# Top-2 expert stage: loads of the half tile's weights cut into pieces and issued ahead, plan table one entry longer, last tile's interleave moved

A Trainium2 kernel in raw Bass, reviewed for correctness before it was run.

## The reference

~~~python
import numpy as np
import jax
import jax.numpy as jnp
def _softmax(x, axis=-1):
    return jax.nn.softmax(x, axis=axis)
def _gelu(x):
    return jax.nn.gelu(x, approximate=True)
def _silu(x):
    return jax.nn.silu(x)
def _sigmoid(x):
    return jax.nn.sigmoid(x)
def _layernorm(x, axis=-1, eps=1e-05):
    m = jnp.mean(x, axis=axis, keepdims=True)
    v = jnp.var(x, axis=axis, keepdims=True)
    return (x - m) / jnp.sqrt(v + eps)
def _scatter_add(tgt, idx, src, axis=0):
    return tgt.at[idx].add(src)
def _segment_sum(src, seg, n):
    return jax.ops.segment_sum(src, seg, n)
kernel_name = 'mk_xattn_ffn_d2_seqx_r4_f62e88'
def setup_inputs(seed: int=0):
    np.random.seed(seed)
    _w = jnp.asarray
    def _rec_inputs():
        import jax
        import jax.numpy as jnp
        _rk = jax.random.key(seed)
        x = 7.22e-05 + 1 * jax.random.normal(jax.random.fold_in(_rk, 1), (4, 1024, 256), jnp.float32)
        _lenS = 1024 - jax.random.randint(jax.random.fold_in(_rk, 7), (4,), 0, max(1, 1024 // 4) + 1, jnp.int32)
        _lenS2 = 64 - jax.random.randint(jax.random.fold_in(_rk, 8), (4,), 0, max(1, 64 // 4) + 1, jnp.int32)
        _ctx_768P = jax.random.normal(jax.random.fold_in(_rk, 11), (4, 16, 192), jnp.float32)
        _ctx_768c = jax.random.dirichlet(jax.random.fold_in(_rk, 511), 0.3 * jnp.ones((16,), jnp.float32), (4, 64))
        _ctx_768t = jnp.einsum('bsk,bkd->bsd', _ctx_768c, _ctx_768P)
        _ctx_768t = _ctx_768t * jax.lax.rsqrt(jnp.mean(jnp.square(_ctx_768t)) + 1e-12) * 0.953939
        ctx_768 = -0.000191848 + 0.999787 * (_ctx_768t + 0.3 * jax.random.normal(jax.random.fold_in(_rk, 611), (4, 64, 192), jnp.float32))
        _validS = jnp.arange(1024)[None, :] < _lenS[:, None]
        _validS2 = jnp.arange(64)[None, :] < _lenS2[:, None]
        _causal = jnp.tril(jnp.ones((1024, 1024), dtype=bool))
        mask_BxS2_bk0 = jnp.logical_not(jnp.broadcast_to(_validS2[:, :], (4, 64)))
        return (x, ctx_768, mask_BxS2_bk0)
    x, ctx_768, mask_BxS2_bk0 = _rec_inputs()
    def _L0_xattn_setup():
        import jax, jax.numpy as jnp
        import numpy as np
        HEADS = 8
        DIM_HEAD = 64
        QUERY_DIM = 256
        CONTEXT_DIM = 192
        INNER = HEADS * DIM_HEAD
        key = jax.random.key(seed)
        ks = jax.random.split(key, 8)
        b, n, j = (4, 512, 512)
        x = jax.random.normal(ks[0], (b, n, QUERY_DIM), dtype=jnp.float32)
        context = jax.random.normal(ks[1], (b, j, CONTEXT_DIM), dtype=jnp.float32)
        mask = jax.random.randint(ks[2], (b, j), 0, 2).astype(jnp.bool_)
        W_q = jax.random.normal(ks[3], (QUERY_DIM, INNER), dtype=jnp.float32) / np.sqrt(QUERY_DIM)
        W_k = jax.random.normal(ks[4], (CONTEXT_DIM, INNER), dtype=jnp.float32) / np.sqrt(CONTEXT_DIM)
        W_v = jax.random.normal(ks[5], (CONTEXT_DIM, INNER), dtype=jnp.float32) / np.sqrt(CONTEXT_DIM)
        W_o = jax.random.normal(ks[6], (INNER, QUERY_DIM), dtype=jnp.float32) / np.sqrt(INNER)
        b_o = jax.random.normal(ks[7], (QUERY_DIM,), dtype=jnp.float32) * 0.01
        return {'x': x, 'context': context, 'mask': mask, 'W_q': W_q, 'W_k': W_k, 'W_v': W_v, 'W_o': W_o, 'b_o': b_o}
    _L0_xattn_all = _L0_xattn_setup()
    _L0_xattn_in = {k: v for k, v in _L0_xattn_all.items() if k in ('W_q', 'W_k', 'W_v', 'W_o', 'b_o')}
    del _L0_xattn_all
    def _L0_ffn_setup():
        import jax, jax.numpy as jnp
        import numpy as np
        N_EXPERTS = 8
        CAP_FACTOR = 1.25
        BATCH, SEQ, DMODEL, DFF = (4, 512, 256, 1024)
        key = jax.random.key(seed)
        k0, k1, k2, k3 = jax.random.split(key, 4)
        x = jax.random.normal(k0, (BATCH, SEQ, DMODEL), dtype=jnp.float32)
        Wr = jax.random.normal(k1, (DMODEL, N_EXPERTS), dtype=jnp.float32) * 0.02
        W1 = jax.random.normal(k2, (N_EXPERTS, DMODEL, DFF), dtype=jnp.float32) * 0.02
        W2 = jax.random.normal(k3, (N_EXPERTS, DFF, DMODEL), dtype=jnp.float32) * 0.02
        return {'x': x, 'Wr': Wr, 'W1': W1, 'W2': W2}
    _L0_ffn_all = _L0_ffn_setup()
    _L0_ffn_in = {k: v for k, v in _L0_ffn_all.items() if k in ('Wr', 'W1', 'W2')}
    del _L0_ffn_all
    def _L1_xattn_setup():
        import jax, jax.numpy as jnp
        import numpy as np
        HEADS = 16
        DIM_HEAD = 64
        QUERY_DIM = 256
        CONTEXT_DIM = 192
        INNER = HEADS * DIM_HEAD
        SCALE = DIM_HEAD ** (-0.5)
        key = jax.random.key(seed)
        ks = jax.random.split(key, 7)
        B, Sq, Skv = (4, 512, 512)
        x = jax.random.normal(ks[0], (B, Sq, QUERY_DIM), dtype=jnp.float32)
        context = jax.random.normal(ks[1], (B, Skv, CONTEXT_DIM), dtype=jnp.float32)
        w_q = jax.random.normal(ks[2], (QUERY_DIM, INNER), dtype=jnp.float32) / np.sqrt(QUERY_DIM)
        w_k = jax.random.normal(ks[3], (CONTEXT_DIM, INNER), dtype=jnp.float32) / np.sqrt(CONTEXT_DIM)
        w_v = jax.random.normal(ks[4], (CONTEXT_DIM, INNER), dtype=jnp.float32) / np.sqrt(CONTEXT_DIM)
        w_o = jax.random.normal(ks[5], (INNER, QUERY_DIM), dtype=jnp.float32) / np.sqrt(INNER)
        b_o = jax.random.normal(ks[6], (QUERY_DIM,), dtype=jnp.float32) * 0.02
        return {'x': x, 'context': context, 'w_q': w_q, 'w_k': w_k, 'w_v': w_v, 'w_o': w_o, 'b_o': b_o}
    _L1_xattn_all = _L1_xattn_setup()
    _L1_xattn_in = {k: v for k, v in _L1_xattn_all.items() if k in ('w_q', 'w_k', 'w_v', 'w_o', 'b_o')}
    del _L1_xattn_all
    def _L1_ffn_setup():
        import jax, jax.numpy as jnp
        import numpy as np
        B, S, H, I, E, K = (2, 512, 256, 512, 8, 2)
        key = jax.random.key(seed)
        k1, k2, k3, k4, k5 = jax.random.split(key, 5)
        scale_h = 1.0 / np.sqrt(H)
        scale_i = 1.0 / np.sqrt(I)
        return {'x': jax.random.normal(k1, (B, S, H), dtype=jnp.float32), 'Wg': jax.random.normal(k2, (H, E), dtype=jnp.float32) * scale_h, 'W11': jax.random.normal(k3, (E, H, I), dtype=jnp.float32) * scale_h, 'W12': jax.random.normal(k4, (E, H, I), dtype=jnp.float32) * scale_h, 'W2': jax.random.normal(k5, (E, I, H), dtype=jnp.float32) * scale_i}
    _L1_ffn_all = _L1_ffn_setup()
    _L1_ffn_in = {k: v for k, v in _L1_ffn_all.items() if k in ('Wg', 'W11', 'W12', 'W2')}
    del _L1_ffn_all
    return {'x': x, 'ctx_768': ctx_768, 'mask_BxS2_bk0': mask_BxS2_bk0, 'L0_xattn_W_q': _L0_xattn_in['W_q'], 'L0_xattn_W_k': _L0_xattn_in['W_k'], 'L0_xattn_W_v': _L0_xattn_in['W_v'], 'L0_xattn_W_o': _L0_xattn_in['W_o'], 'L0_xattn_b_o': _L0_xattn_in['b_o'], 'L0_ffn_Wr': _L0_ffn_in['Wr'], 'L0_ffn_W1': _L0_ffn_in['W1'], 'L0_ffn_W2': _L0_ffn_in['W2'], 'L1_xattn_w_q': _L1_xattn_in['w_q'], 'L1_xattn_w_k': _L1_xattn_in['w_k'], 'L1_xattn_w_v': _L1_xattn_in['w_v'], 'L1_xattn_w_o': _L1_xattn_in['w_o'], 'L1_xattn_b_o': _L1_xattn_in['b_o'], 'L1_ffn_Wg': _L1_ffn_in['Wg'], 'L1_ffn_W11': _L1_ffn_in['W11'], 'L1_ffn_W12': _L1_ffn_in['W12'], 'L1_ffn_W2': _L1_ffn_in['W2']}
def reference(x, ctx_768, mask_BxS2_bk0, L0_xattn_W_q, L0_xattn_W_k, L0_xattn_W_v, L0_xattn_W_o, L0_xattn_b_o, L0_ffn_Wr, L0_ffn_W1, L0_ffn_W2, L1_xattn_w_q, L1_xattn_w_k, L1_xattn_w_v, L1_xattn_w_o, L1_xattn_b_o, L1_ffn_Wg, L1_ffn_W11, L1_ffn_W12, L1_ffn_W2):
    import jax
    import jax.numpy as jnp
    def _L0_xattn_ref(x, context, mask, W_q, W_k, W_v, W_o, b_o):
        import jax, jax.numpy as jnp
        import numpy as np
        HEADS = 8
        DIM_HEAD = 64
        QUERY_DIM = 256
        CONTEXT_DIM = 192
        INNER = HEADS * DIM_HEAD
        b, n, _ = x.shape
        j = context.shape[1]
        scale = DIM_HEAD ** (-0.5)
        q = (x @ W_q).reshape(b, n, HEADS, DIM_HEAD)
        k = (context @ W_k).reshape(b, j, HEADS, DIM_HEAD)
        v = (context @ W_v).reshape(b, j, HEADS, DIM_HEAD)
        sim = jnp.einsum('bihd,bjhd->bhij', q, k) * scale
        max_neg = -jnp.finfo(sim.dtype).max
        sim = jnp.where(mask[:, None, None, :], sim, max_neg)
        attn = jax.nn.softmax(sim, axis=-1)
        out = jnp.einsum('bhij,bjhd->bihd', attn, v).reshape(b, n, INNER)
        return out @ W_o + b_o
    def _L0_ffn_ref(x, Wr, W1, W2):
        import jax, jax.numpy as jnp
        import numpy as np
        N_EXPERTS = 8
        CAP_FACTOR = 1.25
        BATCH, SEQ, DMODEL, DFF = (4, 512, 256, 1024)
        B, S, D = x.shape
        E = W1.shape[0]
        cap = int(CAP_FACTOR * B * S / E)
        t = x.reshape(-1, D)
        probs = jax.nn.softmax(t @ Wr, axis=-1)
        idx = jnp.argmax(probs, axis=-1)
        pmax = jnp.max(probs, axis=-1)
        onehot = jax.nn.one_hot(idx, E, dtype=jnp.int32)
        pos = jnp.sum(jnp.cumsum(onehot, axis=0) * onehot, axis=-1) - 1
        kept = pos < cap
        flat = idx * cap + jnp.minimum(pos, cap - 1)
        disp = jnp.zeros((E * cap, D), t.dtype).at[flat].add(t * kept[:, None].astype(t.dtype))
        ein = disp.reshape(E, cap, D)
        h = jax.nn.relu(jnp.einsum('ecd,edf->ecf', ein, W1))
        eout = jnp.einsum('ecf,efd->ecd', h, W2).reshape(E * cap, D)
        comb = jnp.where(kept[:, None], eout[flat], t)
        factor = jnp.where(kept, pmax, jnp.ones_like(pmax))
        out = (comb * factor[:, None]).reshape(B, S, D)
        return out
    def _L1_xattn_ref(x, context, w_q, w_k, w_v, w_o, b_o):
        import jax, jax.numpy as jnp
        import numpy as np
        HEADS = 16
        DIM_HEAD = 64
        QUERY_DIM = 256
        CONTEXT_DIM = 192
        INNER = HEADS * DIM_HEAD
        SCALE = DIM_HEAD ** (-0.5)
        B, Sq, _ = x.shape
        Skv = context.shape[1]
        q = (x @ w_q).reshape(B, Sq, HEADS, DIM_HEAD).transpose(0, 2, 1, 3)
        k = (context @ w_k).reshape(B, Skv, HEADS, DIM_HEAD).transpose(0, 2, 1, 3)
        v = (context @ w_v).reshape(B, Skv, HEADS, DIM_HEAD).transpose(0, 2, 1, 3)
        sim = jnp.einsum('bhid,bhjd->bhij', q, k) * SCALE
        attn = jax.nn.softmax(sim, axis=-1)
        out = jnp.einsum('bhij,bhjd->bhid', attn, v)
        out = out.transpose(0, 2, 1, 3).reshape(B, Sq, INNER)
        return out @ w_o + b_o
    def _L1_ffn_ref(x, Wg, W11, W12, W2):
        import jax, jax.numpy as jnp
        import numpy as np
        B, S, H, I, E, K = (2, 512, 256, 512, 8, 2)
        gate_scores = jax.nn.softmax(x @ Wg, axis=-1)
        topk_scores, topk_idx = jax.lax.top_k(gate_scores, K)
        topk_scores = topk_scores / (topk_scores.sum(-1, keepdims=True) + 1e-08)
        gate = jnp.einsum('bsh,ehi->bsei', x, W11)
        value = jnp.einsum('bsh,ehi->bsei', x, W12)
        fused = gate * jax.nn.sigmoid(gate) * value
        expert_out = jnp.einsum('bsei,eih->bseh', fused, W2)
        gathered = jnp.take_along_axis(expert_out, topk_idx[..., None], axis=2)
        out = jnp.sum(topk_scores[..., None] * gathered, axis=2)
        return out
    x = x + _L0_xattn_ref(_layernorm(x, axis=-1), ctx_768, mask_BxS2_bk0, L0_xattn_W_q, L0_xattn_W_k, L0_xattn_W_v, L0_xattn_W_o, L0_xattn_b_o)
    x = x + _L0_ffn_ref(_layernorm(x, axis=-1), L0_ffn_Wr, L0_ffn_W1, L0_ffn_W2)
    x = x + _L1_xattn_ref(_layernorm(x, axis=-1), ctx_768, L1_xattn_w_q, L1_xattn_w_k, L1_xattn_w_v, L1_xattn_w_o, L1_xattn_b_o)
    x = x + _L1_ffn_ref(_layernorm(x, axis=-1), L1_ffn_Wg, L1_ffn_W11, L1_ffn_W12, L1_ffn_W2)
    return x
_drawn_inputs = setup_inputs
def setup_inputs(seed=0):
    import zlib
    import numpy as np
    out = dict(_drawn_inputs(seed))
    spreads = {}
    factors = {}
    for name, (base, spread) in spreads.items():
        noise = np.random.default_rng([zlib.crc32(name.encode()), seed]).standard_normal(out[name].shape)
        drawn = base * np.exp(spread * noise) if base else spread * noise
        out[name] = jnp.asarray(drawn.astype(out[name].dtype))
    for name, factor in factors.items():
        out[name] = (out[name] * factor).astype(out[name].dtype)
    return out
~~~

## The kernel before

This version passed the check below.

Parts that the change does not touch are left out, as marked.

~~~python
from contextlib import ExitStack
import numpy as np
import concourse.bass as bass
import concourse.mybir as mybir
from concourse.alu_op_type import AluOpType as ALU
F32 = mybir.dt.float32
F32R = mybir.dt.float32r
BF16 = mybir.dt.bfloat16
I32 = mybir.dt.int32
U8 = mybir.dt.uint8
ACT = mybir.ActivationFunctionType
AX = mybir.AxisListType
P = 128
B, SEQ, D = 4, 1024, 256
TOK = B * SEQ
NT = TOK // P
KC = D // P
KEYS, CTX, DH = 64, 192, 64
CP = CTX // 2
E = 8
EPS = 1e-5
BIG = -3.3895313892515355e38
G = 4
CAP = int(1.25 * TOK / E)
F0 = 1024
D0_ROWS = E * CAP + TOK
F1 = 512
T1 = 256
ROOM = TOK + T1
IDLE_ROW = E * ROOM
D1_ROWS = IDLE_ROW + T1
NF, NH = 2 * TOK // T1, E - 1
NT1 = NF + NH
NP = NF + (NH + 1) // 2
META = 4
DW = D + META
def is_int(v):
    return isinstance(v, (int, np.integer))
def wait(eng, sem, value):
    if not is_int(value) or value > 0:
        eng.wait_ge(sem, value)
class Chain:
    def __init__(self, eng, sem, round_, n):
        self.eng, self.sem, self.base, self.n, self.j = eng, sem, round_ * n, n, 0
    def __call__(self, ins):
        self.j += 1
        ins.then_inc(self.sem, 1)
        self.eng.wait_ge(self.sem, self.base + self.j)
    def end(self):
        assert self.j == self.n, (self.j, self.n)
class Steps:
# ... lines 52 to 55 left out
    def more(self, n, hold=()):
        while n > 0 and self.steps:
            if isinstance(self.steps[0], tuple) and any(self.steps[0][0] is s for s in hold):
                return
            s = self.steps.pop(0)
# ... lines 61 to 70 left out
def counted(base):
    def need(eng, sem, value):
        if not is_int(value) or value > 0:
            eng.wait_ge(sem, base.get(sem, 0) + value)
    return need
class Program:
# ... lines 77 to 80 left out
    def sb(self, name, shape, dt=F32):
        return self.keep.enter_context(self.nc.sbuf_tensor(name, shape, dt))
    def at(self, kib, name, shape, dt=F32):
        size = int(np.prod(shape[1:])) * mybir.dt.size(dt)
        assert int(kib * 1024) % 32 == 0 and kib * 1024 + size <= ARENA * 1024, (name, kib, size)
        return self.nc.alloc_sbuf_tensor_at(name, shape, dt, offset=self.arena + int(kib * 1024))
    def sem(self, name):
        return self.nc.alloc_semaphore(name=name)
# ... lines 89 to 92 left out
ARENA = 172
HALF = 1 / 16
def constants(p, ins):
    p.arena = p.nc.sbuf_base + -p.nc.sbuf_base % 512
    pad = p.arena - (p.nc.sbuf_base + -p.nc.sbuf_base % 32)
    p.keep.enter_context(p.nc.sbuf_tensor("arena", [P, ARENA * 256 + pad // 4], F32))
# ... lines 99 to 107 left out
    p.iota_i = p.sb("iota_i", [P, NT], I32)
    p.tab = p.sb("tab", [P, 3, NT1], I32)
    p.own = p.sb("own", [P, NT1, 1])
    p.spare = p.sb("spare", [P, T1 // P, 1])
    p.shift = p.sb("shift", [P, T1 // P, 1])
# ... lines 113 to 116 left out
    p.psum = p.keep.enter_context(p.nc.psum_tensor("psum", [P, 8, 512], F32))
# ... lines 118 to 122 left out
    def loads(e):
        for q in range(4):
            t = slice(q * NT // 4, (q + 1) * NT // 4)
            e.dma_start(p.x[:, t, 0:D], ins["x"].rearrange("(t p) d -> p t d", p=P)[:, t, :]).then_inc(p.s_x[q], 16)
        e.wait_ge(p.s_zero, 1)
        for q in range(E):
# ... lines 129 to 131 left out
            e.dma_start(p.d0[r0:r0 + n, :].rearrange("(p r) d -> p (r d)", p=P),
                        p.zero[:, 0:n // P * D]).then_inc(p.s_zeroed, 16)
        e.dma_start(p.d1[IDLE_ROW:IDLE_ROW + T1, :].rearrange("(p r) d -> p (r d)", p=P),
                    p.zero[:, 0:T1 // P * DW]).then_inc(p.s_zeroed, 16)
        e.dma_start(p.out[TOK:TOK + T1, :].rearrange("(p r) d -> p (r d)", p=P),
# ... lines 137 to 147 left out
    def vector(e):
        e.memset(p.zero[:, :], 0.0).then_inc(p.s_zero, 1)
        for j in range(E):
            e.memset(p.expert8[:, :, j:j + 1], float(j)).then_inc(p.s_vec, 1)
            e.memset(p.first8[:, :, j:j + 1], float(E - j)).then_inc(p.s_vec, 1)
        e.wait_ge(p.s_sel, 3)
        e.tensor_copy(p.token[:, :], p.iota_i[:, :]).then_inc(p.s_vec, 1)
# ... lines 155 to 158 left out
ZEROED = 16 * (2 * E + 2)
# ... lines 160 to 162 left out
VECTOR = 2 * E + 1
def attention_setup(p, layer, ins, base, before):
    H = 8 if layer == 0 else 16
    PR, W, INNER = H // 2, H * KEYS, H * DH
    NB = W // 512
# ... lines 168 to 206 left out
    RING_M = 4
    N_BANK, RING_N = 4, 3
    UNITS = 2 * PR // 4
    KV_BANKS = (0, 1, 2, 3)
    KV_AT = {NT - 2: range(0, 3), NT - 1: range(3, 6), NT: range(6, 8), NT + 1: range(8, 9)}
    KV_AFTER = range(9, 2 * PR)
# ... lines 213 to 322 left out
    def vector(e):
        for j in range(E):
            e.memset(p.next[:, :, j:j + 1], float(j * (CAP if layer == 0 else ROOM))).then_inc(s_next, 1)
        if layer == 0:
            e.wait_ge(s_keep_u, 16)
# ... lines 328 to 379 left out
def attention(p, layer, ins, setup, base, before):
    ps = p.psum
    m_hi, m_lo, n_hi, n_lo, masked, wr = setup.m_hi, setup.m_lo, setup.n_hi, setup.n_lo, setup.masked, p.wr[layer]
    H = 8 if layer == 0 else 16
    CH = 1 if layer == 0 else 2
    RA = 5 if layer == 0 else 12
    NR = 18 if layer == 0 else 24
    PR, W = H // 2, H * KEYS
    NB = W // 512
    TC = T1 // P
    n = f"L{layer}_"
    GROUPS = [(a, a + G) for a in range(0, NT - 4 - 4 * layer, G)] + [(a, a + 2) for a in range(NT - 4 - 4 * layer, NT, 2)]
    FIRST, LAST = -8, NT + 5
    LAG = 10 if layer == 0 else 9
    RING = 12
# ... lines 395 to 446 left out
    S = p.both
# ... lines 448 to 458 left out
    S_BANK, T_BANK, O_BANK, X_BANK = 0, 4, 6, 7
    RANK0 = 256
    LOGITS = slice(RANK0 + (G + 1) * E, RANK0 + (G + 2) * E)
# ... lines 462 to 512 left out
    def tensor(e, ahead=None):
        e.wait_ge(p.s_sel, 3)
        for t in iters:
# ... lines 516 to 585 left out
            if g is not None:
                N = GROUPS[g][1] - GROUPS[g][0]
# ... lines 588 to 595 left out
                mm.then_inc(s_pos, 1)
    def scalar(e, ahead=None):
        for t in iters:
            if ok(t + 8) and t < -4:
# ... lines 600 to 681 left out
    def routing(e, g):
        a, b = GROUPS[g]
        N = b - a
        bc = [P, N, E]
        TT, TS, STT, RED = e.tensor_tensor, e.tensor_scalar, e.scalar_tensor_tensor, e.tensor_reduce
        v = lambda x: x[:, 0:N, :]
        wide = lambda x: x.to_broadcast(bc)
        l = lg[:, (g % 2) * G:(g % 2) * G + N, :]
        gs = slice(a, b)
        o1 = oh[:, 0:N, 0, :]
        top = v(f1) if layer == 0 else p.x[:, gs, D + 3:D + 4]
# ... lines 693 to 711 left out
        if layer == 0:
            steps += [lambda: TS(v(r4), top, -float(CAP), float((E + 1) * CAP), ALU.mult, ALU.add),
                      lambda: e.reciprocal(v(r2), v(r2))]
        else:
# ... lines 716 to 726 left out
        if layer == 0:
            own = own_row[:, gs, :]
            c1 = c12[:, 0:N, 0, :]
            steps += [lambda: TT(c1, v(pos), v(oh_b), ALU.mult),
                      lambda: RED(v(r3)[:, :, 0], c1, AX.X, ALU.add),
                      lambda: TT(v(r4), v(r3), v(r4), ALU.is_lt),
                      lambda: TT(v(r3), v(r3), own, ALU.subtract),
                      lambda: TT(v(r3), v(r3), v(r4), ALU.mult),
                      lambda: STT(v(r2), v(r2), -1.0, v(r4), ALU.add, ALU.mult),
                      lambda: TS(p.factor0[:, gs], v(r2)[:, :, 0], 1.0, None, ALU.add),
                      lambda: TT(p.row0[:, gs], v(r3)[:, :, 0], own[:, :, 0], ALU.add)]
        else:
            both = [P, N, CH, E]
# ... lines 740 to 743 left out
    def plan_constants(q):
        need(q, s_num, 1)
        q.tensor_copy(num[:, :, 0], num_i[:, :]).then_inc(s_pc, 1)
        need(q, s_pc, 1)
        q.tensor_scalar(num_t[:, :], num[:, :, 0], float(T1), None, ALU.mult).then_inc(s_pc, 1)
        q.tensor_scalar(back[:, :, 0], num[:, 0:NH + 1, 0], -1.0, float(NH - 1), ALU.mult, ALU.add).then_inc(s_pc, 1)
        for h in range(2):
            q.memset(second[:, h::2, :], float(h * P)).then_inc(s_pc, 1)
        q.tensor_scalar(t_off[:, :], p.expert8[:, 0, :], -float(ROOM), float(P - 1), ALU.mult, ALU.add).then_inc(s_pc, 1)
        q.tensor_tensor(upto[:, :, :], p.expert8[:, :, :].to_broadcast([P, E, E]),
                        p.expert8[:, :, :].rearrange("p o e -> p e o").to_broadcast([P, E, E]), ALU.is_le).then_inc(s_pc, 1)
        for r in range(TC):
            q.tensor_scalar(p.spare[:, r, :], p.token[:, r:r + 1], float(TOK), None, ALU.add).then_inc(s_pc, 1)
            q.tensor_scalar(p.shift[:, r, :], p.token[:, r:r + 1], -1.0, float(T1), ALU.mult, ALU.add).then_inc(s_pc, 1)
    def plan(q):
        b0, b1 = ps[:, S_BANK, :], ps[:, S_BANK + 1, :]
        t_a, t_u = b0[:, 0:E].bitcast(I32), b0[:, 8:8 + E].bitcast(I32)
        pi, oi = b0[:, 16:16 + E].bitcast(I32), b0[:, 24:24 + E].bitcast(I32)
        prod = b0[:, 64:64 + 2 * E * E].rearrange("p (x a b) -> p x a b", x=2, a=E)
        own_p, own_o, row_p, row_o = b0[:, 192:192 + NP], owner_half[:, :], b0[:, 256:256 + NP], b0[:, 304:304 + NH + 1]
        rows_c = b0[:, 320:320 + NH + 1]
        cmp_p = b1[:, 0:NP * E].rearrange("p (a b) -> p a b", a=NP)
        cmp_o = b1[:, NP * E:(NP + NH + 1) * E].rearrange("p (a b) -> p a b", a=NH + 1)
        wide = lambda a, k: a[:, None, :].to_broadcast([P, k, E])
        twice = lambda a: a[:, NF:NP, None].to_broadcast([P, NP - NF, 2])
        halves = lambda a: a.rearrange("p (a b) -> p a b", b=2)
        q.tensor_copy(tail_i[:, :], p.next[:, 0, :]).then_inc(s_tab, 1)
        need(q, s_exp, NT)
        need(q, s_pc, 7 + 2 * TC)
        c = Chain(q, s_tb, 0, 19)
        c(q.tensor_tensor(t_a, p.next[:, 0, :], t_off[:, :], ALU.add))
        c(q.tensor_scalar(t_u, t_a, 7, None, ALU.arith_shift_right))
        q.tensor_scalar(pi, t_u, 1, None, ALU.arith_shift_right)
        c(q.tensor_scalar(oi, t_u, 1, None, ALU.bitwise_and))
        c(q.tensor_copy(pairs_odd[:, :], b0[:, 16:32].bitcast(I32)))
        c(q.tensor_tensor(prod, pairs_odd[:, :].rearrange("p (x e) -> p x e", x=2)[:, :, None, :].to_broadcast([P, 2, E, E]),
                          upto[:, None, :, :].to_broadcast([P, 2, E, E]), ALU.mult))
        c(q.tensor_reduce(ends[:, :, :], prod, AX.X, ALU.add))
        c(q.scalar_tensor_tensor(ends[:, 0, E - 1:E], ends[:, 1, E - 1:E], float(E), ends[:, 0, E - 1:E], ALU.is_ge, ALU.add))
        q.tensor_tensor(cmp_o, back[:, :, :].to_broadcast([P, NH + 1, E]), wide(ends[:, 1, :], NH + 1), ALU.is_ge)
        c(q.tensor_tensor(cmp_p, num[:, :, :].to_broadcast([P, NP, E]), wide(ends[:, 0, :], NP), ALU.is_ge))
        q.tensor_reduce(own_o, cmp_o, AX.X, ALU.add)
        c(q.tensor_reduce(own_p, cmp_p, AX.X, ALU.add))
        q.tensor_scalar(owner[:, :], own_p, float(E - 1), None, ALU.min)
        c(q.tensor_scalar(p.own[:, 0:NF, 0], own_p[:, 0:NF], -1.0, float(E), ALU.mult, ALU.add))
        c(q.tensor_tensor(halves(own_o), twice(own_p), halves(own_o), ALU.min))
        q.tensor_scalar(p.tab[:, 1, 0:NF], owner[:, 0:NF], 0.0, None, ALU.add)
        q.tensor_scalar(p.tab[:, 1, NF:NT1], own_o[:, 0:NH], float(E - 1), None, ALU.min)
        q.tensor_scalar(p.tab[:, 2, 0:2], owner[:, 0:2], 1.0, None, ALU.min)
        q.tensor_tensor(p.tab[:, 2, 2:NF], owner[:, 2:NF], owner[:, 0:NF - 2], ALU.not_equal).then_inc(s_tab, 1)
        c(q.tensor_scalar(p.own[:, NF:NT1, 0], own_o[:, 0:NH], -1.0, float(E), ALU.mult, ALU.add))
        c(q.tensor_scalar(room[:, :], pairs_odd[:, 0:E], -float(T1), float(ROOM), ALU.mult, ALU.add))
        c(q.scalar_tensor_tensor(step[:, :], pairs_odd[:, 1:E + 1], float(T1), room[:, :], ALU.mult, ALU.add))
        q.tensor_tensor(cmp_o, cmp_o, wide(step[:, :], NH + 1), ALU.mult)
        c(q.tensor_tensor(cmp_p, cmp_p, wide(room[:, :], NP), ALU.mult))
        q.tensor_reduce(rows_c, cmp_o, AX.X, ALU.add)
        c(q.tensor_reduce(row_p, cmp_p, AX.X, ALU.add))
        q.tensor_scalar(row_o, rows_c, room[:, 0:1], float(ROOM), ALU.subtract, ALU.add)
        c(q.tensor_tensor(first[:, :], row_p, num_t[:, :], ALU.add))
        c(q.tensor_tensor(halves(row_half[:, :]), twice(first[:, :]), halves(second[:, :, 0]), ALU.add))
        c(q.tensor_tensor(row_o, row_o, row_half[:, :], ALU.min))
        q.tensor_scalar(p.tab[:, 0, 0:NF], first[:, 0:NF], float(IDLE_ROW), None, ALU.min)
        q.tensor_scalar(p.tab[:, 0, NF:NT1], row_o[:, 0:NH], float(IDLE_ROW), None, ALU.min).then_inc(s_tab, 1)
        c.end()
    def vector(e):
        e.wait_ge(p.s_vec, VECTOR)
        if layer == 0:
            e.tensor_scalar(own_row[:, :, 0], p.token[:, :], float(E * CAP), None, ALU.add).then_inc(s_const, 1)
        else:
            e.tensor_scalar(p.x[:, :, D + 2], p.token[:, :], -float(TOK + T1), None, ALU.add).then_inc(s_const, 1)
        need(e, s_const, 1)
        setup.need(e, setup.s_next, E)
        todo = []
        per = 3 if layer == 0 else 4
        for t in iters:
            if ok(t + 8) and t < -4:
                setup.vector_m(e, t + 8)
            if -4 <= t < 0:
                setup.vector_n(e, t + 4)
            if t == 2 and layer == 1:
                e.memset(zero[:, :], 0.0).then_inc(s_zero, 1)
                plan_constants(e)
# ... lines 826 to 837 left out
            if g is not None:
                N = GROUPS[g][1] - GROUPS[g][0]
# ... lines 840 to 847 left out
            def more(k):
                k = 2 * NR if t >= NT else 2 * k if t >= NT - 4 and layer == 1 else k
                while todo and k > 0:
                    g, s = todo[0]
                    before = s.j
# ... lines 853 to 871 left out
            x6 = p.x[:, t + 6, 0:D] if ok(t + 6) else None
            if ok(t + 6) and layer == 1:
                need(e, s_got[(t + 6) % G], 16 * ((t + 6) // G + 1))
                e.scalar_tensor_tensor(x6, got[:, (t + 6) % G, :], p.factor0[:, t + 6:t + 7], x6,
                                       ALU.mult, ALU.add).then_inc(s_cmb, 1)
            more(per - 2)
            if ok(t + 6) and layer == 0 and (t + 6) % (NT // 4) == 0:
                e.wait_ge(p.s_x[(t + 6) // (NT // 4)], 16)
            if ok(t + 6):
# ... lines 881 to 906 left out
    st.s_out, st.s_sim, st.s_lg, st.s_posr, st.s_xfTc = s_out, s_sim, s_lg, s_posr, s_xfTc
    st.s_tab = s_tab if layer == 1 else None
    st.GROUPS = len(GROUPS)
    st.done = {s: NT for s in (s_bn1, s_ag1, s_bn2, s_ag2, s_nb2, s_xn, s_xT, s_xThi, s_xTlo, s_sim, s_mx, s_exp, s_rcp, s_p,
# ... lines 911 to 916 left out
def experts_capacity(p, ins, setup, rows_from):
    ps = p.psum
    FC, TC = F0 // P, CAP // P
    HALVES = ((0, 3), (3, 2))
# ... lines 921 to 932 left out
    S = lambda name: p.sem(n + name)
# ... lines 934 to 942 left out
    UP_BANK, Y_BANK = 0, 6
    X_BANK = 0
# ... lines 945 to 955 left out
    def load_w2(q, e):
        wait(q, s_w2lo, e)
        q.dma_start(w2[:, :, :], w2_d[:, e, :, :]).then_inc(s_w2, 16)
    def load_x(q, e):
        wait(q, s_xT, TC * e)
# ... lines 961 to 965 left out
    def store_raw(q, e, j):
        q.wait_ge(s_rhi, 2 * e + j + 1)
        q.dma_start(p.up1[e, :, j, 0, :], raw_hi[:, :].bitcast(F32)).then_inc(s_sthi, 16)
        q.wait_ge(s_rlo, 2 * e + j + 1)
        q.dma_start(p.up1[e, :, j, 1, :], raw_lo[:, :].bitcast(F32)).then_inc(s_stlo, 16)
    def sync(q, kv_store, late, later):
        setup.need(q, setup.s_nlo, setup.NS)
# ... lines 973 to 1054 left out
    def scalar(q, kv, s_kvst):
# ... lines 1056 to 1061 left out
        def split_w2(e, par):
            q.wait_ge(s_w2, 16 * (e + 1))
            q.activation(w2_hi[par][:, :, :], w2[:, :, :], ACT.Copy).then_inc(s_w2hi, 1)
        def split_x(e):
            for c in range(TC):
                q.wait_ge(s_xT, TC * e + c + 1)
# ... lines 1068 to 1099 left out
    def vector(q):
        def split_w(e, par):
            q.wait_ge(s_w1hi, e + 1)
            q.tensor_tensor(w1_lo[par][:, :, :], w1[:, :, :], w1_hi[par][:, :, :].bitcast(F32),
                            ALU.subtract).then_inc(s_w1lo, 1)
        def split_x(e):
            for c in range(TC):
                q.wait_ge(s_xThi, TC * e + c + 1)
# ... lines 1108 to 1161 left out
def experts_top2(p, ins, rows_from):
    ps = p.psum
    FC, TC = F1 // P, T1 // P
    NM = 6
# ... lines 1166 to 1177 left out
    S = lambda name: p.sem(n + name)
# ... lines 1179 to 1182 left out
    UP_BANK, X_BANK, Y_BANK = 0, 4, 6
# ... lines 1184 to 1186 left out
    hup = at(118, "half_up_w", [P, 2, 2, KC, F1], F32R)
    hw2 = at(134, "half_w2", [P, FC, D])
    hw2_hi, hw2_lo = (at(k, x, [P, FC, D], F32R) for k, x in ((138, "half_w2_hi"), (142, "half_w2_lo")))
    hxin = at(60.5, "half_xin", [P, DW])
    hxT_hi, hxT_lo = (at(k, x, [P, KC, P], F32R) for k, x in ((62 + HALF, "half_xT_hi"), (63 + HALF, "half_xT_lo")))
    hsg, hhf = (at(k, x, [P, F1]) for k, x in ((65, "half_sg"), (67, "half_hf")))
    hT_hi, hT_lo = (at(k, x, [P, FC, P], F32R) for k, x in ((70 + HALF, "half_hT_hi"), (72 + HALF, "half_hT_lo")))
    hy = at(75, "half_y", [P, D])
    hwt, hdest = at(76, "half_wt", [P, 1]), at(76.25, "half_dest", [P, 1], I32)
    hma, hmb = (at(k, x, [P, 1]) for k, x in ((76.5, "half_ma"), (76.75, "half_mb")))
    sh_w, sh_w2, sh_x = (S(f"half_{x}_loaded") for x in ("w1", "w2", "x"))
    sh_xT, sh_xThi, sh_xTlo, sh_w2hi, sh_w2lo = (S("half_" + x) for x in ("xT", "xT_hi", "xT_lo", "w2_hi", "w2_lo"))
    sh_up, sh_sg, sh_hf, sh_hT, sh_hhi, sh_hlo, sh_dn, sh_y = (
        S("half_" + x) for x in ("up", "silu", "h", "hT", "hT_hi", "hT_lo", "down", "y_scaled"))
    sh_mt, sh_add = S("half_meta_steps"), S("half_rows_added")
    def nth(i):
        return (i + 2) // 2 if is_int(i) else (i + 2) >> 1
    def slots(eng, body, last):
        body(0)
        with eng.Fori(1, NH) as j:
            body(j)
        last(4 * NH)
    assert NF == 4 * (NH + 1)
    def land(eng, i):
        if not is_int(i):
            eng.sem_inc(p.s_land, 1)
    def entry(q, row, i, top):
        return q.value_load(p.tab[0:1, row, i:i + 1] if is_int(i) else p.tab[0:1, row, bass.ds(i, 1)], min_val=0, max_val=top)
    def first_weights(q):
        rows_from.need(q, rows_from.s_sim, NT)
        for par in range(2):
            q.dma_start(up_w[:, par, :, :, :, :].rearrange("p j w c f -> p (j w c f)").bitcast(F32),
                        up_d[0, :, :]).then_inc(s_ahead, 16)
            q.dma_start(w2[:, par, :, :], w2_d[:, 0, :, :]).then_inc(s_ahead, 16)
    def sync(q):
        def load_up(i, par):
            e = entry(q, 1, i, E - 1)
            new = entry(q, 2, i, 1)
            wait(q, s_up, FC * (i - 1))
            land(q, i)
            q.dma_start(up_w[:, par, :, :, :, :].rearrange("p j w c f -> p (j w c f)").bitcast(F32),
                        up_d[e, :, :], cond=new).then_inc(s_w[par], 16)
        def load_w2(i, par):
            e = entry(q, 1, i, E - 1)
            new = entry(q, 2, i, 1)
            wait(q, s_w2lo, i - 1)
            land(q, i)
            q.dma_start(w2[:, par, :, :], w2_d[:, e, :, :], cond=new).then_inc(s_w2[par], 16)
        def load_x(i, par):
            r = entry(q, 0, i, IDLE_ROW)
            wait(q, s_mt, NM * (i - 1))
            wait(q, s_xT, i - 1)
# ... lines 1239 to 1241 left out
        def half_load_x(j):
            r = entry(q, 0, NF + j, IDLE_ROW)
            wait(q, sh_mt, NM * j)
            wait(q, sh_xT, j)
# ... lines 1246 to 1251 left out
        def body(j):
            if not is_int(j):
                loads(4 * j + 1, 1)
            loads(4 * j + 2, 0)
# ... lines 1256 to 1261 left out
        q.wait_ge(s_ahead, 16 * 4)
        q.wait_ge(rows_from.s_tab, 2)
        for i in range(2):
            load_up(i, i)
            load_w2(i, i)
        q.wait_ge(rows_from.s_tab, 3)
        rows_from.rows_landed(q)
        rows_from.tails_landed(q)
# ... lines 1270 to 1272 left out
    def tensor(q):
# ... lines 1274 to 1277 left out
                q.wait_ge(sh_xTlo, half + 1)
            for c in range(TC):
                for kc in range(KC):
                    mm = q.transpose(ps[:, X_BANK + kc, c * P:(c + 1) * P],
                                     xin[:, par, c, kc * P:(kc + 1) * P], p.ident[:, :])
            mm.then_inc(s_xT, 1)
        def half_transposes(j):
            q.wait_ge(sh_x, 16 * (j + 1))
            q.wait_ge(s_xTlo, 4 * j + 3)
            for kc in range(KC):
                mm = q.transpose(ps[:, X_BANK + kc, 0:P], hxin[:, kc * P:(kc + 1) * P], p.ident[:, :])
            mm.then_inc(sh_xT, 1)
        def up(i, par, half=None, between=None):
            q.wait_ge(s_xTlo, i + 1)
            q.wait_ge(s_w[par], 16 * nth(i))
            if half is not None:
                q.wait_ge(sh_hf, half + 1)
            for m in range(FC):
                if m == 2 and between:
                    between()
                if m == 2 and half is not None:
                    q.wait_ge(sh_hlo, half + 1)
                wait(q, s_hf, i * FC + m - 3)
                for v in range(2):
                    bank = ps[:, UP_BANK + m, v * T1:(v + 1) * T1]
                    k = 0
                    for c in range(KC):
                        for w, x in ((0, xT_hi), (0, xT_lo), (1, xT_hi)):
                            mm = q.matmul(bank, up_w[:, par, v, w, c, m * P:(m + 1) * P], x[:, c, :],
                                          start=(k == 0), stop=(k == 3 * KC - 1))
                            k += 1
                mm.then_inc(s_up, 1)
        def half_up(j):
            q.wait_ge(sh_xTlo, j + 1)
            q.wait_ge(sh_w, 16 * (j + 1))
            for v in range(2):
                q.wait_ge(s_hf, (4 * j + 2) * FC + v + 1)
                k = 0
                for c in range(KC):
                    for w, x in ((0, hxT_hi), (0, hxT_lo), (1, hxT_hi)):
                        mm = q.matmul(ps[:, UP_BANK + v, :], x[:, c, :], hup[:, v, w, c, :],
                                      start=(k == 0), stop=(k == 3 * KC - 1))
                        k += 1
                mm.then_inc(sh_up, 1)
        def half_turn(j):
            q.wait_ge(sh_hf, j + 1)
            q.wait_ge(s_hf, (4 * j + 2) * FC + 3)
            for m in range(FC):
                mm = q.transpose(ps[:, UP_BANK + 2, m * P:(m + 1) * P], hhf[:, m * P:(m + 1) * P], p.ident[:, :])
            mm.then_inc(sh_hT, 1)
        def down(i, par, half=None):
            wait(q, s_w2lo, i + 1)
            wait(q, s_hlo, (i + 1) * FC)
# ... lines 1331 to 1351 left out
        def body(j):
            a = 4 * j
            up(a, 0)
            transposes(a + 1, 1)
            if not is_int(j):
                down(a - 1, 1, j - 1)
            up(a + 1, 1)
# ... lines 1359 to 1366 left out
            half_turn(j)
            up(a + 3, 1, j)
            transposes(a + 4, 0)
            half_down(j)
        def last(a):
            for k in range(3):
                up(a + k, k % 2)
                transposes(a + k + 1, 1 - k % 2)
                down(a + k - 1, 1 - k % 2, NH - 1 if k == 0 else None)
            up(a + 3, 1, between=lambda: down(a + 2, 0))
            down(a + 3, 1)
        rows_from.need(q, rows_from.s_lg, NT)
        rows_from.need(q, rows_from.s_posr, rows_from.GROUPS)
        rows_from.rows_landed(q)
        keep_busy(q, p, Y_BANK)
        transposes(0, 0)
        slots(q, body, last)
    def scalar(q):
        def half_loads(j):
            e = entry(q, 1, NF + j, E - 1)
            wait(q, sh_up, 2 * j)
            land(q, j)
            q.dma_start(hup[:, :, :, :, :].rearrange("p j w c f -> p (j w c f)").bitcast(F32), up_d[e, :, :]).then_inc(sh_w, 16)
            wait(q, sh_w2lo, j)
            land(q, j)
            q.dma_start(hw2[:, :, :], w2_d[:, e, :, :]).then_inc(sh_w2, 16)
        def split_w2(i, par):
            q.wait_ge(s_w2[par], 16 * nth(i))
            wait(q, s_dn, TC * (i - 1))
            q.activation(w2_hi[:, par, :, :], w2[:, par, :, :], ACT.Copy).then_inc(s_w2hi, 1)
        def split_x(i, par):
            q.wait_ge(s_xT, i + 1)
            q.activation(xT_hi[:, :, :], ps[:, X_BANK:X_BANK + KC, 0:T1], ACT.Copy).then_inc(s_xThi, 1)
        def half_split_x(j):
            q.wait_ge(sh_xT, j + 1)
            q.activation(hxT_hi[:, :, :], ps[:, X_BANK:X_BANK + KC, 0:P], ACT.Copy).then_inc(sh_xThi, 1)
        def hidden_hi(i, par, m):
            q.wait_ge(s_hf, i * FC + m + 1)
            if m == 0:
                wait(q, s_dn, TC * (i - 1))
            q.activation(h_hi[:, par, m, :], hf[:, m, :], ACT.Copy).then_inc(s_hhi, 1)
        def full(i, par, behind):
            for m in range(FC):
                q.wait_ge(s_up, i * FC + m + 1)
                wait(q, s_hf, (i - 1) * FC + m + 1)
                q.activation(sg[:, m, :], ps[:, UP_BANK + m, 0:T1], ACT.Silu).then_inc(s_sg, 1)
                if m == 0:
                    split_w2(i, par)
                if 0 < m < 3:
                    hidden_hi(i, par, m - 1)
            behind()
            for m in (2, 3):
                hidden_hi(i, par, m)
        def half(j):
            q.wait_ge(sh_up, 2 * j + 1)
            wait(q, sh_hf, j)
            q.activation(hsg[:, :], ps[:, UP_BANK, :], ACT.Silu).then_inc(sh_sg, 1)
            q.wait_ge(sh_w2, 16 * (j + 1))
            wait(q, sh_dn, j)
            q.activation(hw2_hi[:, :, :], hw2[:, :, :], ACT.Copy).then_inc(sh_w2hi, 1)
            split_x(4 * j + 3, 1)
            q.wait_ge(sh_hT, j + 1)
            q.activation(hT_hi[:, :, :].rearrange("p m t -> p (m t)"), ps[:, UP_BANK + 2, :], ACT.Copy).then_inc(sh_hhi, 1)
        def body(j):
            a = 4 * j
            full(a, 0, lambda: split_x(a + 1, 1))
            half_loads(j)
            full(a + 1, 1, lambda: split_x(a + 2, 0))
            full(a + 2, 0, lambda: half_split_x(j))
            half(j)
            full(a + 3, 1, lambda: split_x(a + 4, 0))
        def last(a):
            for k in range(4):
                full(a + k, k % 2, lambda: split_x(a + k + 1, 1 - k % 2) if k < 3 else None)
        split_x(0, 0)
        slots(q, body, last)
    def vector(q):
        def hidden_lo(i, par, m):
            q.wait_ge(s_hhi, i * FC + m + 1)
            q.tensor_tensor(h_lo[:, par, m, :], hf[:, m, :], h_hi[:, par, m, :].bitcast(F32),
                            ALU.subtract).then_inc(s_hlo, 1)
        def split_w2(i, par):
            q.wait_ge(s_w2hi, i + 1)
            q.tensor_tensor(w2_lo[:, par, :, :], w2[:, par, :, :], w2_hi[:, par, :, :].bitcast(F32),
                            ALU.subtract).then_inc(s_w2lo, 1)
        def split_x(i, par):
            q.wait_ge(s_xThi, i + 1)
            q.tensor_tensor(xT_lo[:, :, :], ps[:, X_BANK:X_BANK + KC, 0:T1], xT_hi[:, :, :].bitcast(F32),
                            ALU.subtract).then_inc(s_xTlo, 1)
        def half_split_x(j):
            q.wait_ge(sh_xThi, j + 1)
            q.tensor_tensor(hxT_lo[:, :, :], ps[:, X_BANK:X_BANK + KC, 0:P], hxT_hi[:, :, :].bitcast(F32),
                            ALU.subtract).then_inc(sh_xTlo, 1)
        def own(i):
            return p.own[:, i:i + 1, 0] if is_int(i) else p.own[:, bass.ds(i, 1), 0]
        def meta(i, par):
            m = lambda j: xin[:, par, :, D + j:D + j + 1]
            TT, STT = q.tensor_tensor, q.scalar_tensor_tensor
            return Steps(q, s_mt, i * NM, [
                (s_x[par], 16 * nth(i)),
                lambda: TT(ma[:, :, :], m(0), m(1), ALU.subtract),
                lambda: STT(ma[:, :, 0], xin[:, par, :, D + 3], own(i), ma[:, :, 0], ALU.is_equal, ALU.mult),
                lambda: TT(wt[:, par, :, :], ma[:, :, :], m(1), ALU.add),
                lambda: STT(mb[:, :, 0], xin[:, par, :, D + 2], 0.0, p.shift[:, :, 0], ALU.is_lt, ALU.mult),
                lambda: TT(mb[:, :, :], mb[:, :, :], p.spare[:, :, :], ALU.add),
                lambda: TT(mb[:, :, :], mb[:, :, :], m(2), ALU.add)])
        def half_meta(j):
            m = lambda k: hxin[:, D + k:D + k + 1]
            TT, STT = q.tensor_tensor, q.scalar_tensor_tensor
            return Steps(q, sh_mt, j * NM, [
                lambda: TT(hma[:, :], m(0), m(1), ALU.subtract),
                lambda: STT(hma[:, :], m(3), own(NF + j), hma[:, :], ALU.is_equal, ALU.mult),
                lambda: TT(hwt[:, :], hma[:, :], m(1), ALU.add),
                lambda: STT(hmb[:, :], m(2), 0.0, p.shift[:, 0, :], ALU.is_lt, ALU.mult),
                lambda: TT(hmb[:, :], hmb[:, :], p.spare[:, 0, :], ALU.add),
                lambda: TT(hmb[:, :], hmb[:, :], m(2), ALU.add)])
        def outputs(i, par):
            for c in range(TC):
                wait(q, s_dn, TC * i + c + 1)
                wait(q, s_mt, NM * (i + 1))
                q.tensor_scalar(y[:, par, c, :], ps[:, Y_BANK + c, 0:D], wt[:, par, c, :], None,
                                ALU.mult).then_inc(s_y, 1)
        def half_outputs(j):
            q.wait_ge(sh_dn, j + 1)
            q.tensor_scalar(hy[:, :], ps[:, Y_BANK, 0:D], hwt[:, :], None, ALU.mult).then_inc(sh_y, 1)
        def full(i, par, behind, output, between=False):
            small = meta(i, par)
            for m in range(FC):
                if m == 2 and between:
                    output()
                q.wait_ge(s_sg, i * FC + m + 1)
                wait(q, s_hlo, (i - 1) * FC + m + 1)
                q.tensor_tensor(hf[:, m, :], ps[:, UP_BANK + m, T1:2 * T1], sg[:, m, :],
                                ALU.mult).then_inc(s_hf, 1)
                small.more(NM // 3)
                if m == 1:
                    split_w2(i, par)
                if 0 < m < 3:
                    hidden_lo(i, par, m - 1)
            behind()
            for m in (2, 3):
                hidden_lo(i, par, m)
            assert small.j == NM
            if not between:
                output()
            wait(q, s_mt, NM * (i + 1))
            wait(q, s_add, 16 * TC * (i - 1))
            q.tensor_copy(dest[:, par, :, :], mb[:, :, :])
        def half(j):
# ... lines 1516 to 1518 left out
            q.tensor_tensor(hhf[:, :], ps[:, UP_BANK + 1, :], hsg[:, :], ALU.mult).then_inc(sh_hf, 1)
            split_x(4 * j + 3, 1)
            half_meta(j).more(NM)
            q.wait_ge(sh_w2hi, j + 1)
            q.tensor_tensor(hw2_lo[:, :, :], hw2[:, :, :], hw2_hi[:, :, :].bitcast(F32), ALU.subtract).then_inc(sh_w2lo, 1)
            outputs(4 * j + 2, 0)
            q.wait_ge(sh_hhi, j + 1)
# ... lines 1526 to 1531 left out
        def body(j):
            a = 4 * j
            full(a, 0, lambda: split_x(a + 1, 1), lambda: None if is_int(j) else outputs(a - 1, 1))
            full(a + 1, 1, lambda: split_x(a + 2, 0), lambda: outputs(a, 0))
            full(a + 2, 0, lambda: half_split_x(j), lambda: outputs(a + 1, 1))
            half(j)
            full(a + 3, 1, lambda: split_x(a + 4, 0), lambda: half_outputs(j))
        def last(a):
            for k in range(4):
                full(a + k, k % 2, lambda: split_x(a + k + 1, 1 - k % 2) if k < 3 else None,
                     lambda: outputs(a + k - 1, 1 - k % 2), between=(k == 3))
            outputs(a + 3, 1)
        split_x(0, 0)
        slots(q, body, last)
    def gpsimd(q):
# ... lines 1547 to 1561 left out
        def body(j):
            a = 4 * j
            if not is_int(j):
                add(a - 1, 1, j - 1)
            add(a, 0)
# ... lines 1567 to 1569 left out
        def last(a):
            add(a - 1, 1, NH - 1)
            for k in range(4):
                add(a + k, k % 2)
        rows_from.x_stored(q)
        slots(q, body, last)
        q.wait_ge(s_add, 16 * TC * NF)
        q.wait_ge(sh_add, 16 * NH)
    st = Stage()
    st.first_weights = first_weights
    st.sync, st.tensor, st.scalar, st.gpsimd, st.vector = sync, tensor, scalar, gpsimd, vector
    return st
def build(nc, ins, out):
    p = Program(nc)
    p.out = out
    p.d0 = nc.dram_tensor("rows0", [D0_ROWS, D], F32, kind="Internal").ap()
    p.d1 = nc.dram_tensor("rows1", [D1_ROWS, DW], F32, kind="Internal").ap()
    p.kv1 = nc.dram_tensor("kv1", [2, P, 8 * B * KEYS], F32, kind="Internal").ap()
    p.up1 = nc.dram_tensor("up1", [E, P, 2, 2, KC * F1], F32, kind="Internal").ap()
    p.s_land = p.sem("landing")
    first = constants(p, ins)
    setup0 = attention_setup(p, 0, ins, {}, None)
    att0 = attention(p, 0, ins, setup0, {}, None)
# ... lines 1593 to 1596 left out
    with nc.Block() as block:
        @block.sync
        def _(e):
            setup0.context_loads(e)
            setup0.loads(e)
            setup0.late_loads(e)
            first.loads(e)
            setup1.context_loads(e)
            exp0.sync(e, setup1.kv_store, setup1.loads, setup1.v_loads)
# ... lines 1606 to 1643 left out
def kernel(x, ctx_768, mask_BxS2_bk0, L0_xattn_W_q, L0_xattn_W_k, L0_xattn_W_v, L0_xattn_W_o, L0_xattn_b_o,
# ... lines 1645 to 1661 left out
    ins = {name: nc.dram_tensor("in_" + name, v.shape, mybir.dt.from_np(v.dtype), kind="ExternalInput").ap()
           for name, v in arrays.items()}
    out = nc.dram_tensor("out", (TOK + T1, D), F32, kind="ExternalOutput").ap()
# ... lines 1665 to 1668 left out
~~~

## The change

The half tile's up-projection and down-projection weights used to arrive in two large transfers, both issued in the same trip that used them. The change splits them into eight and two pieces that the scalar queue issues between activations. Half 0 is loaded before the loop, and the first two up pieces of each later half are loaded during the last full tile of the trip before. The plan table gains an eighth half entry so that the look-ahead in the last trip has a valid expert to read, and the final tile places the previous tile's down-projection one step later.

~~~diff
--- before.py
+++ after.py
@@ -29,9 +29,9 @@
 ROOM = TOK + T1
 IDLE_ROW = E * ROOM
 D1_ROWS = IDLE_ROW + T1
 NF, NH = 2 * TOK // T1, E - 1
-NT1 = NF + NH
+NT1 = NF + NH + 1
 NP = NF + (NH + 1) // 2
 META = 4
 DW = D + META
 def is_int(v):
@@ -787,12 +787,12 @@
         q.tensor_scalar(owner[:, :], own_p, float(E - 1), None, ALU.min)
         c(q.tensor_scalar(p.own[:, 0:NF, 0], own_p[:, 0:NF], -1.0, float(E), ALU.mult, ALU.add))
         c(q.tensor_tensor(halves(own_o), twice(own_p), halves(own_o), ALU.min))
         q.tensor_scalar(p.tab[:, 1, 0:NF], owner[:, 0:NF], 0.0, None, ALU.add)
-        q.tensor_scalar(p.tab[:, 1, NF:NT1], own_o[:, 0:NH], float(E - 1), None, ALU.min)
+        q.tensor_scalar(p.tab[:, 1, NF:NT1], own_o[:, :], float(E - 1), None, ALU.min)
         q.tensor_scalar(p.tab[:, 2, 0:2], owner[:, 0:2], 1.0, None, ALU.min)
         q.tensor_tensor(p.tab[:, 2, 2:NF], owner[:, 2:NF], owner[:, 0:NF - 2], ALU.not_equal).then_inc(s_tab, 1)
-        c(q.tensor_scalar(p.own[:, NF:NT1, 0], own_o[:, 0:NH], -1.0, float(E), ALU.mult, ALU.add))
+        c(q.tensor_scalar(p.own[:, NF:NT1, 0], own_o[:, :], -1.0, float(E), ALU.mult, ALU.add))
         c(q.tensor_scalar(room[:, :], pairs_odd[:, 0:E], -float(T1), float(ROOM), ALU.mult, ALU.add))
         c(q.scalar_tensor_tensor(step[:, :], pairs_odd[:, 1:E + 1], float(T1), room[:, :], ALU.mult, ALU.add))
         q.tensor_tensor(cmp_o, cmp_o, wide(step[:, :], NH + 1), ALU.mult)
         c(q.tensor_tensor(cmp_p, cmp_p, wide(room[:, :], NP), ALU.mult))
@@ -802,9 +802,9 @@
         c(q.tensor_tensor(first[:, :], row_p, num_t[:, :], ALU.add))
         c(q.tensor_tensor(halves(row_half[:, :]), twice(first[:, :]), halves(second[:, :, 0]), ALU.add))
         c(q.tensor_tensor(row_o, row_o, row_half[:, :], ALU.min))
         q.tensor_scalar(p.tab[:, 0, 0:NF], first[:, 0:NF], float(IDLE_ROW), None, ALU.min)
-        q.tensor_scalar(p.tab[:, 0, NF:NT1], row_o[:, 0:NH], float(IDLE_ROW), None, ALU.min).then_inc(s_tab, 1)
+        q.tensor_scalar(p.tab[:, 0, NF:NT1], row_o, float(IDLE_ROW), None, ALU.min).then_inc(s_tab, 1)
         c.end()
     def vector(e):
         e.wait_ge(p.s_vec, VECTOR)
         if layer == 0:
@@ -1292,9 +1292,9 @@
             q.wait_ge(s_w[par], 16 * nth(i))
             if half is not None:
                 q.wait_ge(sh_hf, half + 1)
             for m in range(FC):
-                if m == 2 and between:
+                if m == 3 and between:
                     between()
                 if m == 2 and half is not None:
                     q.wait_ge(sh_hlo, half + 1)
                 wait(q, s_hf, i * FC + m - 3)
@@ -1308,9 +1308,9 @@
                             k += 1
                 mm.then_inc(s_up, 1)
         def half_up(j):
             q.wait_ge(sh_xTlo, j + 1)
-            q.wait_ge(sh_w, 16 * (j + 1))
+            q.wait_ge(sh_w, 16 * 8 * (j + 1))
             for v in range(2):
                 q.wait_ge(s_hf, (4 * j + 2) * FC + v + 1)
                 k = 0
                 for c in range(KC):
@@ -1381,16 +1381,18 @@
         keep_busy(q, p, Y_BANK)
         transposes(0, 0)
         slots(q, body, last)
     def scalar(q):
-        def half_loads(j):
-            e = entry(q, 1, NF + j, E - 1)
+        def half_load_up(j, e, piece):
+            v, w, c = piece // 4, piece // 2 % 2, piece % 2
             wait(q, sh_up, 2 * j)
             land(q, j)
-            q.dma_start(hup[:, :, :, :, :].rearrange("p j w c f -> p (j w c f)").bitcast(F32), up_d[e, :, :]).then_inc(sh_w, 16)
+            q.dma_start(hup[:, v, w, c, :].bitcast(F32), p.up1[e, :, v, w, c * F1:(c + 1) * F1]).then_inc(sh_w, 16)
+        def half_load_w2(j, e, piece):
+            m = slice(piece * FC // 2, (piece + 1) * FC // 2)
             wait(q, sh_w2lo, j)
             land(q, j)
-            q.dma_start(hw2[:, :, :], w2_d[:, e, :, :]).then_inc(sh_w2, 16)
+            q.dma_start(hw2[:, m, :], w2_d[:, e, m, :]).then_inc(sh_w2, 16)
         def split_w2(i, par):
             q.wait_ge(s_w2[par], 16 * nth(i))
             wait(q, s_dn, TC * (i - 1))
             q.activation(w2_hi[:, par, :, :], w2[:, par, :, :], ACT.Copy).then_inc(s_w2hi, 1)
@@ -1404,10 +1406,12 @@
             q.wait_ge(s_hf, i * FC + m + 1)
             if m == 0:
                 wait(q, s_dn, TC * (i - 1))
             q.activation(h_hi[:, par, m, :], hf[:, m, :], ACT.Copy).then_inc(s_hhi, 1)
-        def full(i, par, behind):
+        def full(i, par, behind, ahead=None):
             for m in range(FC):
+                if ahead:
+                    ahead(m)
                 q.wait_ge(s_up, i * FC + m + 1)
                 wait(q, s_hf, (i - 1) * FC + m + 1)
                 q.activation(sg[:, m, :], ps[:, UP_BANK + m, 0:T1], ACT.Silu).then_inc(s_sg, 1)
                 if m == 0:
@@ -1420,26 +1424,42 @@
         def half(j):
             q.wait_ge(sh_up, 2 * j + 1)
             wait(q, sh_hf, j)
             q.activation(hsg[:, :], ps[:, UP_BANK, :], ACT.Silu).then_inc(sh_sg, 1)
-            q.wait_ge(sh_w2, 16 * (j + 1))
+            q.wait_ge(sh_w2, 16 * 2 * (j + 1))
             wait(q, sh_dn, j)
             q.activation(hw2_hi[:, :, :], hw2[:, :, :], ACT.Copy).then_inc(sh_w2hi, 1)
             split_x(4 * j + 3, 1)
             q.wait_ge(sh_hT, j + 1)
             q.activation(hT_hi[:, :, :].rearrange("p m t -> p (m t)"), ps[:, UP_BANK + 2, :], ACT.Copy).then_inc(sh_hhi, 1)
         def body(j):
             a = 4 * j
-            full(a, 0, lambda: split_x(a + 1, 1))
-            half_loads(j)
-            full(a + 1, 1, lambda: split_x(a + 2, 0))
-            full(a + 2, 0, lambda: half_split_x(j))
+            e = None if is_int(j) else entry(q, 1, NF + j, E - 1)
+            def ahead(first):
+                def pieces(m):
+                    if m % 2 == 1:
+                        half_load_up(j, e, first + m // 2)
+                    if m == 2 and first < 6:
+                        half_load_w2(j, e, first // 2 - 1)
+                return None if is_int(j) else pieces
+            def ahead_next(m):
+                if m % 2 == 1:
+                    half_load_up(j + 1, e_next, m // 2)
+            full(a, 0, lambda: split_x(a + 1, 1), ahead(2))
+            full(a + 1, 1, lambda: split_x(a + 2, 0), ahead(4))
+            full(a + 2, 0, lambda: half_split_x(j), ahead(6))
             half(j)
-            full(a + 3, 1, lambda: split_x(a + 4, 0))
+            e_next = entry(q, 1, NF + j + 1, E - 1)
+            full(a + 3, 1, lambda: split_x(a + 4, 0), ahead_next)
         def last(a):
             for k in range(4):
                 full(a + k, k % 2, lambda: split_x(a + k + 1, 1 - k % 2) if k < 3 else None)
         split_x(0, 0)
+        e = entry(q, 1, NF, E - 1)
+        for piece in range(8):
+            half_load_up(0, e, piece)
+        for piece in range(2):
+            half_load_w2(0, e, piece)
         slots(q, body, last)
     def vector(q):
         def hidden_lo(i, par, m):
             q.wait_ge(s_hhi, i * FC + m + 1)
@@ -1491,9 +1511,9 @@
             q.tensor_scalar(hy[:, :], ps[:, Y_BANK, 0:D], hwt[:, :], None, ALU.mult).then_inc(sh_y, 1)
         def full(i, par, behind, output, between=False):
             small = meta(i, par)
             for m in range(FC):
-                if m == 2 and between:
+                if m == 3 and between:
                     output()
                 q.wait_ge(s_sg, i * FC + m + 1)
                 wait(q, s_hlo, (i - 1) * FC + m + 1)
                 q.tensor_tensor(hf[:, m, :], ps[:, UP_BANK + m, T1:2 * T1], sg[:, m, :],
~~~

## The check

The check is the build for the chip, then a run in the instruction-level simulator with its race detector on. The run must end, and the outputs must be finite and agree with the reference within bounds. The ways it can end:

A. it passes
B. a data race: two accesses to the same memory (SBUF, PSUM or DRAM) that nothing orders, a PSUM bank conflict among them
C. a semaphore race: a wait that different increments can meet, or an increment or clear that is not ordered with a wait and can change what the wait sees
D. deadlock or hang: instructions wait on each other for ever, whether the build finds the cycle, the simulator stops, or the run times out
E. NaN or inf turns up in an output or on the way
F. wrong values: finite, but they differ from the reference by more than the check allows
G. a read of memory that was never written or still holds another tile's data, or an access out of bounds
H. the build refuses the kernel: no space, an operand or instruction that the hardware rules do not allow, or a check of the builder such as low-precision accumulation
I. the chip stops the program with an error

## The review, before the run

**`hup` reuse.** The scalar queue's DMAs write it and `half_up` reads it. Every piece is preceded by `wait(q, sh_up, 2 * j)`. `half_up` increments `sh_up` twice per half, so pieces of half j+1 start only after both groups of half j finish. `ahead_next` passes j+1, so it waits for 2j+2. Safe.

**`sh_w` counts.** Half 0 gets 8 pieces before `slots`. `body(0)` adds pieces 0 and 1 of half 1, because `ahead` returns None for an integer j. Each `body(j)`, j = 1..6, adds pieces 2–3, 4–5 and 6–7, then pieces 0–1 of half j+1. At `half_up(j)` exactly 8(j+1) transfers have been issued, matching `16 * 8 * (j + 1)`. The page "DMA: Bandwidth & Descriptors" of the Trainium skill warns that transfers sharing a semaphore can fill each other's counts. Here the wait asks for the whole total, and no piece of half j+1 can be in flight before it passes.

**`hw2` and `sh_w2`.** Pieces 0 and 1 go out at m == 2 of the first two full tiles, so the count is 32(j+1), as waited. `wait(q, sh_w2lo, j)` covers the vector read, and through `sh_w2hi` the scalar read, of the previous half.

**Layout.** `piece // 4, piece // 2 % 2, piece % 2` covers all eight (v, w, c). `up1` is `[E, P, 2, 2, KC*F1]`, so `c * F1:(c + 1) * F1` matches `hup[:, v, w, c, :]`. The `w2` slices are 0:2 and 2:4.

**Table.** NT1 = 40. The largest look-ahead index is 32 + 6 + 1 = 39, in bounds. `own_o` and `row_o` already had NH+1 = 8 computed columns. For column 7, `back` is -1, so the owner count is 0, inside the 0..7 range of `value_load`. `tab` grows from 468 to 480 bytes and `own` from 156 to 160. Rounded to 32 bytes, neither grows. Pieces 0–1 of half 7 are loaded and never read; nothing touches `hup` afterwards.

**Deadlock.** `half_up(j)` now depends on piece 7, issued at m = 3 of the scalar's `full(a + 2)`. To get there the scalar needs `s_up` of m ≤ 2, `s_dn` through tile a and the vector's `s_hf`. `half_up` itself waits on `s_hf` of tile a+2, so it must follow `up(a + 2)`. The `last` pattern (up, transposes, down of the previous tile) puts `down(a)` earlier still, though that part of the tensor `body` is not shown. `ahead_next` waits on a `half_up` that already precedes the `sh_hT` the scalar consumed in `half(j)`. No cycle found.

**Interleave at m == 3.** Tensor and vector move together. `down(a + 2)` needs `s_hlo` and `s_w2lo` from the vector's previous tile only. `up` at m = 2 needs `s_hf` ≥ 4i-1, also from the previous tile. The vector's `outputs(a + 2)` then waits for a `down` that depends on nothing later. The Y banks 6–7 are disjoint from the up banks 0–3. `small` still completes its six steps by m = 2.

**Least trusted: the earlier first load.** Half 0's DMAs into 118–138 KiB now follow only `split_x(0, 0)`, where they used to follow a whole full tile. Attention buffers may have shared that space. That activation waits for `s_xT` ≥ 1. The transposes follow `s_lg`, `s_posr` and `rows_landed`, and they consume `xin`, which sync loads after `s_tab` ≥ 3, `rows_landed` and `tails_landed`. The third `s_tab` increment is the plan's last instruction, so `tab` is ready and the earlier vector work is finished. The DRAM copy in `up1` was already read by sync's own loads before this point. The full arena map is not visible, so a little doubt remains.

Semaphore values stay small: `sh_w` ends at 928. Numerics are unchanged.

Chances: A 80%, B 7%, C 2%, D 4%, E 0.5%, F 2%, G 2%, H 2%, I 0.5%.

Forecast: A

## The result

The version failed with a semaphore race.

~~~text
SemaphoreRace: The program ends on core 0 but no engine of the core is ordered after these semaphore increments. Wait for each on core 0 before the program ends (a plain Pool drain also waits for Pool's own DMAs):
  semaphore $237 E1_half_w1_loaded: Activation (I-11064) (incremented it to 912), Activation (I-11086) (incremented it to 928)
~~~

## The repair

A later version passed the same check. Against the failing version:

~~~diff
--- before.py
+++ after.py
@@ -1454,18 +1454,19 @@
             for k in range(4):
                 full(a + k, k % 2, lambda: split_x(a + k + 1, 1 - k % 2) if k < 3 else None)
         split_x(0, 0)
         e = entry(q, 1, NF, E - 1)
         for piece in range(8):
             half_load_up(0, e, piece)
         for piece in range(2):
             half_load_w2(0, e, piece)
         slots(q, body, last)
+        q.wait_ge(sh_w, 16 * (8 * NH + 2))
     def vector(q):
         def hidden_lo(i, par, m):
             q.wait_ge(s_hhi, i * FC + m + 1)
             q.tensor_tensor(h_lo[:, par, m, :], hf[:, m, :], h_hi[:, par, m, :].bitcast(F32),
                             ALU.subtract).then_inc(s_hlo, 1)
         def split_w2(i, par):
             q.wait_ge(s_w2hi, i + 1)
             q.tensor_tensor(w2_lo[:, par, :, :], w2[:, par, :, :], w2_hi[:, par, :, :].bitcast(F32),
                             ALU.subtract).then_inc(s_w2lo, 1)
~~~

## Why

The fault is a look-ahead that runs one trip too far and leaves its last two transfers with no waiter. In the scalar `body`, `full(a + 3, 1, lambda: split_x(a + 4, 0), ahead_next)` issues `half_load_up(j + 1, e_next, m // 2)` at m = 1 and m = 3 of every trip, the last one included. With `NH = E - 1 = 7`, `slots` runs `body(0)` and then j = 1..6. Halves are numbered 0..6, so trip j = 6 loads two pieces for half 7, and no half 7 exists.

The counts of `sh_w`, named `E1_half_w1_loaded` in the message, are as follows, with each transfer adding 16.

- Before the loop, 8 pieces of half 0 are issued. The count is 128.
- `body(0)` issues only the two look-ahead pieces, because `ahead` returns None for an integer j. The count is 160.
- Each of the six trips j = 1..6 issues 6 pieces of its own half and 2 of the next. That is 48 transfers, or 768, and the count ends at 928.

The waits are in the tensor engine's `half_up`, as `q.wait_ge(sh_w, 16 * 8 * (j + 1))`. The highest, at j = 6, is 16 * 8 * 7 = 896. No other wait on `sh_w` appears. The 57th and 58th transfers raise the count to 912 and 928, and nothing waits for either value. Those are exactly the two increments that the tool lists, both from Activation.

Before the change there was one load per half and one wait per load: 7 transfers, a final count of 112, and a last wait of 16 * 7 = 112. `sh_w2` also stays balanced after the change. It gets 2 pieces before the loop and 2 in each of six trips, so it ends at 224, and the wait in `half(6)` asks for 16 * 2 * 7 = 224. This agrees with the message, which names only `sh_w`.

The repair adds one line after `slots(q, body, last)` on the scalar queue: `q.wait_ge(sh_w, 16 * (8 * NH + 2))`, which is 16 * 58 = 928. The scalar engine is now ordered after every increment of the semaphore. The line did not block in the run that passed. Before the last two transfers `half_load_up` waits for `sh_up` ≥ 14, which `half_up(6)` supplies.

This cures the stated fault. The program no longer ends with those two transfers unawaited. It does not remove their cause: the two pieces of half 7 are still loaded and still unread. Dropping the look-ahead in the last trip, and nothing else of that trip, would remove them and let the count end at 896. That is not run. Calling `body(6)` outside `Fori` as `body(0)` is called would not do this: `ahead_next` does not test `j`, and for an integer j `ahead` returns None, so pieces 2 to 7 of half 6 would not be issued at all.

The repair changes no other line, and the repaired version passed. The pieces' indices, the longer table, the early load of half 0 and the move of `between` to m == 3 therefore had nothing to do with the failure. The extra table entry serves only to give the surplus load a valid expert.

The message does not say whether the two transfers had landed when the program ended. It says that no engine of the core is ordered after their increments.

## On a chip

Nothing shown says that it does harm on a chip: the code issues both transfers before the four full tiles of `last`, nothing reads `hup` after them, and so they would probably have landed long before the end (not run). The code contains no order that guarantees this, and the skill's page "DMA: Bandwidth & Descriptors" wants a DMA semaphore at 0 at its first use, which an increment landing after the program's end could spoil for a later run; no run shows that.

## The review in hindsight

The review had every number it needed. It wrote that "At `half_up(j)` exactly 8(j+1) transfers have been issued", which puts the last wait at 896, and near its end it wrote "`sh_w` ends at 928". It never set the two figures side by side.

It also found the surplus transfers: "Pieces 0–1 of half 7 are loaded and never read; nothing touches `hup` afterwards." There it treated an unread load as a question about the buffer alone and took it to be harmless once no later access to `hup` existed. It did not ask whether an increment nobody waits for is allowed when the program ends.

The code gave a hint before any run. The untouched end of `gpsimd` has `q.wait_ge(s_add, 16 * TC * NF)` and `q.wait_ge(sh_add, 16 * NH)`, closing waits for the full counts of the row adds, whose own code is left out above. The scalar side had no such line for its surplus loads.

Nothing else in the review was contradicted: the repaired version differs by one wait and passed, so the place marked least trusted, the early load of half 0, was sound as far as this check tests it.

## What to carry to other kernels

When a load is moved ahead of the trip that uses it, count the semaphore's final value over all trips and compare it with the largest value that any engine waits for. A look-ahead in the last trip can leave transfers that no consumer awaits, and enlarging a table so that its index is valid does not supply the missing wait. Either leave out the last look-ahead or wait for the full count before the program ends; the second was run here and passed.
